# A change to a kernel

A Trainium2 kernel in Tile for eight cores. Each change is traced through the code before it is run; then its result is given, and at the end why.

## The inputs

From the reference program:

~~~python
kernel_name = 'mk_xattn_ffn_d1_seqx_r4_38bf6c'
~~~

The reference program's inputs, by name, type and shape, before any split over the cores:

~~~text
x: bfloat16 [4, 1024, 256]
ctx_1024: bfloat16 [4, 154, 256]
L0_xattn_Wq: bfloat16 [256, 256]
L0_xattn_Wk: bfloat16 [256, 256]
L0_xattn_Wv: bfloat16 [256, 256]
L0_xattn_Wp: bfloat16 [256, 256]
L0_xattn_bp: bfloat16 [256]
L0_xattn_ln_g: bfloat16 [16]
L0_xattn_ln_b: bfloat16 [16]
L0_ffn_W_gate_router: bfloat16 [256, 8]
L0_ffn_expert_bias: bfloat16 [8]
L0_ffn_Wg: bfloat16 [8, 256, 192]
L0_ffn_Wu: bfloat16 [8, 256, 192]
L0_ffn_Wd: bfloat16 [8, 192, 256]
L0_ffn_Wg_s: bfloat16 [256, 192]
L0_ffn_Wu_s: bfloat16 [256, 192]
L0_ffn_Wd_s: bfloat16 [192, 256]
~~~

## The kernel

This version passes the check below.

~~~python
import contextlib
import numpy as np
from concourse import mybir
import concourse.bass as bass
F16 = mybir.dt.float16
BF = mybir.dt.bfloat16
F32 = mybir.dt.float32
I32 = mybir.dt.int32
A = mybir.ActivationFunctionType
OP = mybir.AluOpType
AX = mybir.AxisListType
NK = 154
NR = NK - 128
H = 256
GU = 768
WE = GU + 512
def input_shard_spec():
    return {
        "x": (("core_a", "core_b"), "hbm", None),
        "ctx_1024": (("core_a", "core_b"), None, None),
    }
def _constants():
    c = {}
    eye = np.eye(128)
    blk = np.kron(np.eye(8), np.ones((16, 16))) / 16.0
    p = np.arange(128)
    c["ident"] = eye
    c["center"] = eye - blk
    c["quad"] = (p[:, None] // 32 == np.arange(4)[None, :]).astype(np.float64)
    c["par"] = ((p[:, None] // 16) % 2 == np.arange(2)[None, :]).astype(np.float64)
    c["one"] = (p[:, None] % 32 == 16 - 16 * np.arange(2)[None, :]).astype(np.float64)
    c["desc"] = np.tile(8.0 - np.arange(8), (128, 1))
    c["blk"] = blk
    c["ones"] = np.ones((128, 128))
    onesm = np.zeros((128, 2, 32))
    onesr = np.zeros((128, 2, 128))
    for q in range(2):
        onesm[:, q, 16 * q : 16 * q + 16] = 1
        for j in range(4):
            onesr[32 * j : 32 * j + NR, q, 32 * j + 16 * q : 32 * j + 16 * q + 16] = 1
    c["onesm"] = onesm.reshape(128, 64)
    c["onesr"] = onesr.reshape(128, 256)
    off, parts, o = {}, [], 0
    for k, v in c.items():
        off[k] = (o, v.shape[1])
        o += v.shape[1]
        parts.append(v)
    return np.concatenate(parts, 1).astype(np.float16), off
def kernel(tc, ins, outs):
    nc = tc.nc
    ctab, coff = _constants()
    cdram = nc.inline_tensor(ctab, name="ctab")
    x_d = ins["x"][0]
    ctx_d = ins["ctx_1024"][0]
    g = lambda n: ins["L0_" + n]
    PE, ACT, DVE, POOL = nc.tensor, nc.scalar, nc.vector, nc.gpsimd
    E = mybir.EngineType
    with contextlib.ExitStack() as held:
        sb = held.enter_context(tc.sbuf_pool(name="sb", bufs=1))
        ps = held.enter_context(tc.psum_pool(name="ps", bufs=1))
        T = lambda shape, dt, name: sb.tile(shape, dt, name=name)
        R = lambda shape, dt, name, bufs=2: sb.tile(shape, dt, name=name, tag=name, bufs=bufs)
        big = [ps.tile([128, 2, 512], F32, name=f"big{i}") for i in range(2)]
        one = [ps.tile([128, 512], F32, name=f"one{i}") for i in range(4)]
        turns = {"big": 0, "m": 0}
        banks = lambda i: (big[i][:, 0, :], big[i][:, 1, :]) if i < 2 else (one[2][:], one[3][:])
        def nextbig():
            turns["big"] += 1
            return big[turns["big"] % 2]
        def nextm():
            turns["m"] += 1
            return one[2 + turns["m"] % 2]
        w3 = lambda t, n: t[:].rearrange("p (a b) -> p a b", b=n)
        cst = T([128, ctab.shape[1]], F16, "cst")
        def C(name, lo=0, hi=None):
            o, w = coff[name]
            return cst[:, o + lo : o + (w if hi is None else hi)]
        x = T([128, 4, 256], BF, "x")
        cx = T([77, 2, 256], BF, "cx")
        wq = T([128, 2, 256], BF, "wq")
        wk = T([128, 2, 256], BF, "wk")
        wv = T([128, 2, 256], BF, "wv")
        wp = T([128, 2, 256], BF, "wp")
        gb = T([128, 2], BF, "gb")
        gr = T([1, 32], BF, "gr")
        bp = T([1, 256], BF, "bp")
        wr = T([128, 2, 8], BF, "wr")
        eb = T([128, 8], BF, "eb")
        we = T([128, 9, WE], BF, "we")
        wgu = we[:, :, 0:GU].rearrange("p e (c f) -> p e c f", c=2)
        wd = we[:, :, GU:WE].rearrange("p e (c f) -> p e c f", c=2)
        w2 = lambda n: g(n)[:].rearrange("(c p) d -> p c d", p=128)
        ks = lambda w: w.rearrange("(c p) f -> p c f", p=128)
        s1 = coff["blk"][0]
        xd = x_d.rearrange("(h p t) d -> p h t d", h=2, t=2)
        nc.sync.dma_start(out=cst[:, :s1], in_=cdram[:, :s1])
        nc.scalar.dma_start(out=wq[:], in_=w2("xattn_Wq"))
        nc.gpsimd.dma_start(out=cx[:], in_=ctx_d[:, :].rearrange("(p k) d -> p k d", k=2))
        nc.sync.dma_start(out=x[:, 0:2, :], in_=xd[:, 0])
        nc.scalar.dma_start(out=wk[:], in_=w2("xattn_Wk"))
        nc.sync.dma_start(out=x[:, 2:4, :], in_=xd[:, 1])
        nc.sync.dma_start(out=gr[:, 0:16], in_=g("xattn_ln_g")[:].unsqueeze(0))
        nc.sync.dma_start(out=gr[:, 16:32], in_=g("xattn_ln_b")[:].unsqueeze(0))
        ACT.preload_act_table_set("natural_log_exp_and_others")
        with nc.allow_non_contiguous_dma(reason="16 layer-norm scales, one per partition"):
            nc.gpsimd.dma_start(
                out=gb[:, 0:1], in_=g("xattn_ln_g")[:].unsqueeze(0).unsqueeze(2).broadcast_to([8, 16, 1])
            )
            nc.gpsimd.dma_start(
                out=gb[:, 1:2], in_=g("xattn_ln_b")[:].unsqueeze(0).unsqueeze(2).broadcast_to([8, 16, 1])
            )
        nc.sync.dma_start(out=cst[:, s1:], in_=cdram[:, s1:])
        nc.sync.dma_start(out=wv[:], in_=w2("xattn_Wv"))
        nc.sync.dma_start(out=wp[:], in_=w2("xattn_Wp"))
        nc.sync.dma_start(out=bp[:], in_=g("xattn_bp")[:].unsqueeze(0))
        nc.sync.dma_start(out=wr[:], in_=ks(g("ffn_W_gate_router")[:]))
        nc.sync.dma_start(out=eb[:], in_=g("ffn_expert_bias")[:].partition_broadcast(128))
        nc.sync.dma_start(out=wgu[:, 8, :, 0:192], in_=ks(g("ffn_Wg_s")[:]))
        nc.sync.dma_start(out=wgu[:, 8, :, 192:256], in_=ks(g("ffn_Wu_s")[:, 128:192]))
        nc.sync.dma_start(out=wgu[:, 8, :, 256:384], in_=ks(g("ffn_Wu_s")[:, 0:128]))
        nc.sync.dma_start(out=wd[:, 8, 0, :], in_=g("ffn_Wd_s")[0:128, :])
        nc.sync.dma_start(out=wd[0:64, 8, 1, :], in_=g("ffn_Wd_s")[128:192, :])
        for e in range(8):
            nc.sync.dma_start(out=wgu[:, e, :, 0:192], in_=ks(g("ffn_Wg")[e]))
            nc.sync.dma_start(out=wgu[:, e, :, 192:256], in_=ks(g("ffn_Wu")[e][:, 128:192]))
            nc.sync.dma_start(out=wgu[:, e, :, 256:384], in_=ks(g("ffn_Wu")[e][:, 0:128]))
        nc.sync.dma_start(out=wd[:, 0:8, 0, :], in_=g("ffn_Wd")[:, 0:128, :].rearrange("e p d -> p e d"))
        nc.sync.dma_start(out=wd[0:64, 0:8, 1, :], in_=g("ffn_Wd")[:, 128:192, :].rearrange("e p d -> p e d"))
        warm = T([128, 512], F16, "warm")
        DVE.memset(warm[:], 0.0)
        def keep_warm(n, bank=None):
            for _ in range(n):
                PE.matmul(bank or big[0][:, 1, :], warm[:, 0:128], warm[:], start=True, stop=True)
        keep_warm(5)
        eps = T([128, 1], F32, "eps")
        DVE.memset(eps[:], 1e-5)
        mhalf = T([128, 2], F32, "mhalf")
        DVE.memset(mhalf[:], -0.5)
        ctxT = T([128, 2, 160], BF, "ctxT")
        krem = T([128, 2, 2, 4, 32], F16, "krem")
        vm = T([128, 2, 8, 2, 16], F16, "vm")
        vr = T([128, 2, 2, 4, 2, 16], F16, "vr")
        h1s, h0s, sgs = (
            [[T([128, w], F16, f"{n}_{h}{i}") for i in range(3)] for h in range(2)]
            for n, w in (("h1", H), ("h0", H), ("sg", 512))
        )
        yss = [T([128, 256], F32, f"ys_{i}") for i in range(2)]
        for t in (ctxT, krem, vm, vr, *h1s[0], *h1s[1]):
            DVE.memset(t[:], 0.0)
        ident, center, quad, desc = C("ident"), C("center"), C("quad"), C("desc")
        msk = T([128, 2, 2], F32, "msk_par")
        gq = T([128, 2, 2], F32, "gq")
        bk = T([128, 2], F32, "bk")
        ebf = T([128, 8], F32, "ebf")
        def turn(src, mat, name, copy, dt=F16):
            dst = T([128, 2, 256], dt, name)
            pt = w3(nextm(), 256)
            for cc in range(2):
                for oc in range(2):
                    PE.matmul(
                        pt[:, cc, oc * 128 : oc * 128 + 128], src[:, oc, cc * 128 : cc * 128 + 128], mat,
                        start=True, stop=True,
                    )
            copy(dst[:], pt)
            return dst
        stx = T([128, 4, 6], F32, "stx")
        mvx = T([128, 4, 2], F32, "mvx")
        evx = T([128, 4, 1], BF, "evx")
        xT = T([128, 2, 2, H], F16, "xT")
        px = big[1][:].rearrange("p h (c t) -> p h c t", c=2)
        qh = [T([128, 2, 2, H], F16, f"qh{h}") for h in range(2)]
        qn = [T([128, 2, H], F16, f"qn{h}") for h in range(2)]
        ql = [T([128, 2, H], F32, f"ql{h}") for h in range(2)]
        qr = [T([128, 2, H], F32, f"qr{h}") for h in range(2)]
        qsq = [T([128, 2, H], BF, f"qsq{h}") for h in range(2)]
        xc = T([128, 4, 256], F16, "xc")
        def turn_x(h):
            for t in range(2):
                for cc in range(2):
                    PE.matmul(
                        big[1][:, h, cc * H + t * 128 : cc * H + t * 128 + 128],
                        xc[:, 2 * h + t, cc * 128 : cc * 128 + 128], ident, start=True, stop=True,
                    )
        def xstats(h):
            ts, hs = (2 * h, 2 * h + 1), slice(2 * h, 2 * h + 2)
            for t in ts:
                DVE.bn_stats(stx[:, t, :], x[:, t, :])
            for t in ts:
                DVE.bn_aggr(mvx[:, t, :], stx[:, t, :])
            for t in ts:
                DVE.tensor_scalar(xc[:, t, :], x[:, t, :], mvx[:, t, 0:1], None, OP.subtract)
            POOL.tensor_scalar(evx[:, hs], mvx[:, hs, 1:2], 1e-5, 1e-5, OP.add, OP.mult)
        def q_matmul(h, pq):
            for oc in range(2):
                for cc in range(2):
                    PE.matmul(
                        pq[:, oc, :], wqT[:, cc, oc * 128 : oc * 128 + 128], xT[:, h, cc, :],
                        start=(cc == 0), stop=(cc == 1),
                    )
        def q_eps(h, pqv):
            for t in range(2):
                PE.matmul(
                    pqv[:, :, t * 128 : t * 128 + 128], evx[:, 2 * h + t, :].broadcast_to([128, 128]),
                    ident.unsqueeze(1).broadcast_to([128, 2, 128]), start=(t == 0), stop=False, skip_group_check=True,
                )
        def q_var(h, pqv):
            PE.matmul(pqv, C("blk"), qsq[h][:], start=False, stop=True, skip_group_check=True)
        def q_scale(h, c, pq):
            DVE.tensor_tensor(qn[h][:, c], pq[:, c], qr[h][:, c], OP.mult)
            for par in range(2):
                (DVE, POOL)[par].tensor_scalar(
                    qh[h][:, par, c], qn[h][:, c], gq[:, 0, par : par + 1], gq[:, 1, par : par + 1], OP.mult, OP.add
                )
        gsq = T([1, 32], F32, "gsq")
        lim = T([1, 4], F32, "lim")
        unsafe = T([1, 1], I32, "unsafe")
        ksq = T([128, 2, 160], BF, "ksq")
        kl = T([128, 2, 160], F32, "kl")
        kr = T([128, 2, 160], F32, "kr")
        kn = T([128, 2, 160], F16, "kn")
        kp = T([128, 2, 2, 160], F16, "kp")
        half = lambda t: w3(t, H)
        pq0, pqv0, pq1, pqv1 = half(one[0]), half(one[1]), half(one[3]), half(one[1])
        pk = one[2][:, 0:320].rearrange("p (a b) -> p a b", b=160)
        pkv = one[3][:, 0:320].rearrange("p (a b) -> p a b", b=160)
        ptc = one[1][:, 0:308].rearrange("p (c k m) -> p c k m", c=2, k=2)
        wvT = T([128, 2, 256], BF, "wvT")
        wpT = T([128, 2, 256], BF, "wpT")
        ctxR = T([128, 2, 4, 32], BF, "ctxR")
        pv, pvr = one[2][:, 0:256], one[2][:, 256:512]
        def turn_w(src, dst, bank, copy):
            pt = w3(bank, 256)
            for cc in range(2):
                for oc in range(2):
                    PE.matmul(
                        pt[:, cc, oc * 128 : oc * 128 + 128], src[:, oc, cc * 128 : cc * 128 + 128], ident,
                        start=True, stop=True,
                    )
            copy(dst[:], pt)
        held.enter_context(tc.manual_schedule(engines={E.PE, E.Activation, E.DVE, E.Pool}))
        POOL.tensor_copy(msk[:, 0, :], C("par"))
        POOL.tensor_copy(msk[:, 1, :], C("one"))
        for i in range(2):
            POOL.tensor_tensor(gq[:, i, :], msk[:, 0, :], gb[:, i : i + 1].broadcast_to([128, 2]), OP.mult)
        turns["m"] = 0
        wqT = turn(wq, center, "wqT", ACT.copy)
        keep_warm(1)
        wkT = turn(wk, center, "wkT", ACT.copy)
        xstats(0)
        for cc in range(2):
            for kc in range(2):
                PE.matmul(
                    ptc[:, cc, kc, :], cx[:, kc, cc * 128 : cc * 128 + 128], ident[0:77, 0:77],
                    start=True, stop=True,
                )
        DVE.tensor_copy(ctxT[:, :, 0:NK], ptc.rearrange("p c k m -> p c (k m)"))
        POOL.tensor_copy(ctxR[:], ctxT[:, :, 128:160].unsqueeze(2).broadcast_to([128, 2, 4, 32]))
        turn_x(0)
        ACT.copy(xT[:, 0], px[:, 0])
        for oc in range(2):
            for cc in range(2):
                PE.matmul(
                    pk[:, oc, :], wkT[:, cc, oc * 128 : oc * 128 + 128], ctxT[:, cc, :],
                    start=(cc == 0), stop=(cc == 1),
                )
        ACT.activation(ksq[:], pk, A.Square)
        keep_warm(1)
        xstats(1)
        q_matmul(0, pq0)
        ACT.activation(qsq[0][:], pq0, A.Square)
        turn_x(1)
        PE.matmul(pkv, C("blk"), ksq[:], start=True, stop=True)
        ACT.activation(kl[:], pkv, A.Ln, bias=eps[:])
        q_eps(0, pqv0)
        q_var(0, pqv0)
        ACT.activation(kr[:], kl[:], A.Exp, scale=-0.5)
        ACT.activation(ql[0][:], pqv0, A.Ln)
        ACT.activation(qr[0][:], ql[0][:], A.Exp, scale=-0.5)
        DVE.tensor_tensor(gsq[:], gr[:], gr[:], OP.mult)
        POOL.tensor_tensor(bk[:], gq[:, 1, :], msk[:, 1, :], OP.add)
        DVE.tensor_copy(xT[:, 1], px[:, 1])
        DVE.tensor_reduce(lim[:, 0:1], gsq[:, 0:16], AX.X, OP.max)
        DVE.tensor_reduce(lim[:, 1:2], gsq[:, 16:32], AX.X, OP.add)
        POOL.tensor_scalar(lim[:, 2:3], lim[:, 0:1], 16.0, lim[:, 1:2], OP.mult, OP.add)
        POOL.tensor_scalar(lim[:, 3:4], lim[:, 2:3], 75.0, None, OP.is_le)
        POOL.tensor_scalar(unsafe[:], lim[:, 3:4], -1.0, 1.0, OP.mult, OP.add)
        DVE.tensor_tensor(kn[:], pk, kr[:], OP.mult)
        for par in range(2):
            (DVE, POOL)[par].tensor_scalar(
                kp[:, par], kn[:], gq[:, 0, par : par + 1], bk[:, par : par + 1], OP.mult, OP.add
            )
        q_matmul(1, pq1)
        q_eps(1, pqv1)
        ACT.activation(qsq[1][:], pq1, A.Square)
        turn_w(wv, wvT, big[0][:, 0, :], ACT.copy)
        q_var(1, pqv1)
        for cc in range(2):
            PE.matmul(pv, ctxT[:, cc, 0:128], wvT[:, cc, :], start=(cc == 0), stop=(cc == 1))
        for cc in range(2):
            PE.matmul(pvr, ctxR[:, cc], wvT[:, cc, :], start=(cc == 0), stop=(cc == 1), skip_group_check=True)
        q_scale(0, 0, pq0)
        flag = nc.values_load(
            unsafe[0:1, 0:1], engines=[E.PE, E.DVE], min_val=0, max_val=1,
            skip_runtime_bounds_check_because="a comparison's result",
        )
        def keys_rest(c):
            for par in range(2):
                POOL.tensor_tensor(
                    krem[:, par, c, :, 0:NR],
                    kp[:, par, c, 128:NK].unsqueeze(1).broadcast_to([128, 4, NR]),
                    quad.unsqueeze(2).broadcast_to([128, 4, NR]),
                    OP.mult,
                )
        mneg = T([128, 4, 2, 16], F16, "mneg")
        mx = T([128, 4], F32, "mx")
        def shift(h, cs):
            with tc.If(flag > 0):
                for t in range(2):
                    for c in cs:
                        for par in range(2):
                            DVE.memset(mneg[:], 0.0)
                            for jj in range(2):
                                s = big[1][:, 1, :]
                                for u in range(2):
                                    r = slice(64 * jj + 32 * u, 64 * jj + 32 * u + 32)
                                    PE.matmul(
                                        s[:, u * H : u * H + NK], qh[h][r, par, c, t * 128 : t * 128 + 128],
                                        kp[r, par, c, 0:NK], start=True, stop=True,
                                    )
                                DVE.tensor_reduce(
                                    mx[:, 2 * jj : 2 * jj + 2], s.rearrange("p (a b) -> p a b", b=H)[:, :, 0:NK], AX.X, OP.max
                                )
                            DVE.tensor_scalar(mneg[:, :, 1 - par, 0], mx[:], -1.0, None, OP.mult)
                            PE.matmul(big[1][:, 1, 0:128], mneg[:], ident, start=True, stop=True)
                            qs = qh[h][:, par, c, t * 128 : t * 128 + 128]
                            DVE.tensor_tensor(qs, big[1][:, 1, 0:128], qs, OP.add)
        x2 = T([128, 4, 256], F32, "x2")
        hT = T([128, 2, 2, H], F16, "hT")
        po, psm = [one[c][:, 0:H] for c in range(2)], [one[c][:, H : 2 * H] for c in range(2)]
        rs = [T([128, 2, H], F32, f"rs{h}") for h in range(2)]
        oT = [T([128, 2, H], F16, f"oT{h}") for h in range(2)]
        def scores(h, c, jj):
            s = one[2] if jj == 2 else nextbig()
            if jj == 2:
                p = R([128, 1, 2 * H], BF, "pr_", 3)
                for par in range(2):
                    PE.matmul(
                        s[:, par * H : par * H + H], krem[:, par, c], qh[h][:, par, c, :], start=True, stop=True
                    )
                ACT.activation(p[:, 0, :], s[:], A.Exp, scale=0.5)
            else:
                p = R([128, 2, 2 * H], BF, "p", 6)
                for par in range(2):
                    for u in range(2):
                        j = 2 * jj + u
                        r = slice(32 * j, 32 * j + 32)
                        PE.matmul(
                            s[:, u, par * H : par * H + H], kp[r, par, c, 0:128], qh[h][r, par, c, :],
                            start=True, stop=True,
                        )
                ACT.activation(p[:], s[:], A.Exp, scale=0.5)
            return p
        def values(c, pa, pb):
            for dst, w in ((psm, "onesm"), (po, None)):
                for par in range(2):
                    for j in range(4):
                        r = slice(32 * j, 32 * j + 32)
                        lw = vm[:, par, 4 * c + j] if w is None else C("onesm", 32 * par, 32 * par + 32)
                        PE.matmul(
                            dst[c][r, :], lw, (pa, pb)[j // 2][:, j % 2, par * H : par * H + H],
                            start=(dst is psm and par == 0), stop=False, skip_group_check=True,
                            tile_position=(0, 32 * j),
                        )
        def values_rest(c, p):
            for dst, w in ((psm, "onesr"), (po, None)):
                for par in range(2):
                    lw = vr[:, par, c] if w is None else C("onesr", 128 * par, 128 * par + 128)
                    PE.matmul(
                        dst[c], lw, p[:, 0, par * H : par * H + H], start=False, stop=(par == 1),
                        skip_group_check=True,
                    )
        def normalise(h, c):
            if (h, c) in ((0, 0), (0, 1)):
                DVE.reciprocal(rs[h][:, c, :], psm[c])
            else:
                ls = T([128, H], F32, f"ls{h}{c}")
                ACT.activation(ls[:], psm[c], A.Ln)
                ACT.activation(rs[h][:, c, :], ls[:], A.Exp, scale=-1.0)
        def weigh(h, c):
            DVE.tensor_tensor(oT[h][:, c, :], po[c], rs[h][:, c, :], OP.mult)
        def place_v():
            v4 = pv.rearrange("p (cj q d) -> p cj q d", q=2, d=16)
            vr5 = pvr.rearrange("p (c j q d) -> p c j q d", c=2, j=4, q=2)
            for par in range(2):
                DVE.tensor_copy(vm[:, par, :, par, :], v4[:, :, par, :])
            for c in range(2):
                for par in range(2):
                    DVE.tensor_tensor(
                        vr[:, par, c, :, par, :], vr5[:, c, :, par, :], quad.unsqueeze(2).broadcast_to([128, 4, 16]),
                        OP.mult,
                    )
        wts = T([128, 4, 8], F32, "wts")
        slw = T([128, 4, 8], F32, "slw")
        lst = [T([1, 16], I32, f"lst{h}") for h in range(2)]
        def proj_x(h, py):
            for t in range(2):
                PE.matmul(
                    py[:, t, :], C("ones")[0:1, :], bp[:], start=(t == 0), stop=False, skip_group_check=True
                )
                PE.matmul(py[:, t, :], ident, x[:, 2 * h + t, :], start=False, stop=False, skip_group_check=True)
        def proj(h, py, c):
            for t in range(2):
                PE.matmul(
                    py[:, t, :], oT[h][:, c, t * 128 : t * 128 + 128], wpT[:, c, :], start=False, stop=(c == 1),
                    skip_group_check=True,
                )
        B = lambda name, h, shape=(128, 2, 8), dt=F32: T(list(shape), dt, f"{name}{h}")
        st = [B("st", h, (128, 2, 6)) for h in range(2)]
        mv = [B("mv", h, (128, 2, 2)) for h in range(2)]
        rstd = [B("rstd", h, (128, 2, 1)) for h in range(2)]
        hh = [B("hh", h, (128, 2, 256), F16) for h in range(2)]
        nb = [B("nb", h, (128, 2, 1)) for h in range(2)]
        z, rz, sc, bs, top, mk = ([B(n, h) for h in range(2)] for n in ("z", "rz", "sc", "bs", "top", "mk"))
        act = [B("act", h, dt=F16) for h in range(2)]
        ws = [B("ws", h, (128, 2, 1)) for h in range(2)]
        key, srt = ([B(n, h, (128, 8)) for h in range(2)] for n in ("key", "srt"))
        hit = [B("hit", h, (1, 8)) for h in range(2)]
        eq = [B("eq", h, (128, 8, 8)) for h in range(2)]
        pw = [B("pw", h, (128, 2, 8, 8)) for h in range(2)]
        def norm_stats(h, py, t):
            DVE.bn_stats(st[h][:, t, :], py[:, t, :])
        def norm_scale(h):
            for t in range(2):
                DVE.bn_aggr(mv[h][:, t, :], st[h][:, t, :])
            DVE.tensor_scalar_add(rstd[h][:], mv[h][:, :, 1:2], 1e-5)
            POOL.tensor_tensor(rstd[h][:], rstd[h][:], mhalf[:].unsqueeze(2), OP.pow)
        def norm_apply(h, py, t, on_act):
            if not on_act:
                DVE.tensor_scalar(
                    hh[h][:, t, :], py[:, t, :], mv[h][:, t, 0:1], rstd[h][:, t, :], OP.subtract, OP.mult
                )
            else:
                DVE.scalar_tensor_tensor(nb[h][:, t, :], mv[h][:, t, 0:1], -1.0, rstd[h][:, t, :], OP.mult, OP.mult)
                ACT.activation(hh[h][:, t, :], py[:, t, :], A.Identity, bias=nb[h][:, t, :], scale=rstd[h][:, t, :])
        def norm_turn(h, bank):
            ph = bank.bitcast(F16)[:, 0:512].rearrange("p (c t) -> p c t", c=2)
            for t in range(2):
                for cc in range(2):
                    PE.transpose(ph[:, cc, t * 128 : t * 128 + 128], hh[h][:, t, cc * 128 : cc * 128 + 128], ident)
            (DVE.tensor_copy, ACT.copy)[h](hT[:, h], ph)
        def route_scores(h, bank):
            pr = bank[:, 0:16].rearrange("p (t e) -> p t e", t=2)
            for t in range(2):
                for cc in range(2):
                    PE.matmul(
                        pr[:, t, :], hT[:, h, cc, t * 128 : t * 128 + 128], wr[:, cc, :],
                        start=(t == 0 and cc == 0), stop=(cc == 1), skip_group_check=True,
                    )
            DVE.tensor_scalar(z[h][:], pr, 1e-6, -80.0, OP.add, OP.max)
            ACT.activation(sc[h][:], z[h][:], A.Silu)
            DVE.reciprocal(rz[h][:], z[h][:])
        def route_pick(h):
            DVE.tensor_tensor(sc[h][:], sc[h][:], rz[h][:], OP.mult)
            DVE.tensor_tensor(bs[h][:], sc[h][:], ebf[:].unsqueeze(1).broadcast_to([128, 2, 8]), OP.add)
            for t in range(2):
                DVE.max(top[h][:, t, :], bs[h][:, t, :])
            DVE.tensor_tensor(act[h][:], bs[h][:], top[h][:, :, 1:2].broadcast_to([128, 2, 8]), OP.is_ge)
        def route_list(h, bank):
            pc = bank[:, 256:264]
            for t in range(2):
                PE.matmul(pc, C("ones"), act[h][:, t, :], start=(t == 0), stop=(t == 1))
            POOL.tensor_tensor(mk[h][:], act[h][:], sc[h][:], OP.mult)
            DVE.scalar_tensor_tensor(key[h][:], pc, 0.5, desc, OP.is_gt, OP.mult)
            DVE.max(srt[h][:], key[h][:])
            DVE.tensor_scalar(lst[h][:, 0:8], srt[h][0:1, :], -float(WE), 8.0 * WE, OP.mult, OP.add)
            DVE.tensor_scalar(hit[h][:], srt[h][0:1, :], 0.5, None, OP.is_gt)
            with nc.allow_low_precision(reason="a count of at most eight"):
                DVE.tensor_reduce(lst[h][:, 8:9], hit[h][:], AX.X, OP.add)
        def route_weights(h):
            hs = slice(2 * h, 2 * h + 2)
            DVE.tensor_reduce(ws[h][:], mk[h][:], AX.X, OP.add)
            DVE.tensor_scalar_add(ws[h][:], ws[h][:], 1e-20)
            DVE.reciprocal(ws[h][:], ws[h][:])
            POOL.tensor_tensor(wts[:, hs, :], mk[h][:], ws[h][:].broadcast_to([128, 2, 8]), OP.mult)
            DVE.tensor_tensor(
                eq[h][:], srt[h][:].unsqueeze(2).broadcast_to([128, 8, 8]),
                desc.unsqueeze(1).broadcast_to([128, 8, 8]), OP.is_equal,
            )
            for t in range(2):
                POOL.tensor_tensor(
                    pw[h][:, t], eq[h][:], wts[:, 2 * h + t, :].unsqueeze(1).broadcast_to([128, 8, 8]), OP.mult
                )
        def route_slots(h):
            DVE.tensor_reduce(slw[:, 2 * h : 2 * h + 2, :], pw[h][:], AX.X, OP.add)
        mine = T([128, 4, 256], BF, "mine")
        nh, ny, nd = [0, 0], [0], [1]
        def gate_up(h, off, gu):
            x, y = banks(gu)
            for m in range(3):
                for cc in range(2):
                    lo = cc * 384 + m * 128
                    lw = wgu[:, 8, cc, m * 128 : m * 128 + 128] if off is None else flat[:, bass.ds(off + lo, 128)]
                    PE.matmul(
                        (x, x, y)[m][:, (m % 2) * H : (m % 2) * H + H], lw, hT[:, h, cc, :],
                        start=(cc == 0), stop=(cc == 1), skip_group_check=True,
                    )
            i = nh[h] % 3
            nh[h] += 1
            ACT.activation(sgs[h][i][:], x, A.Silu)
            return off, x, y, sgs[h][i], h0s[h][i], h1s[h][i]
        def hidden(off, x, y, sg, h0, h1):
            DVE.tensor_tensor(h0[:], y[:, 0:H], sg[:, 0:H], OP.mult)
            DVE.tensor_tensor(h1[0:64, :], x[64:128, H : 2 * H], sg[0:64, H : 2 * H], OP.mult)
            return off, h0, h1
        def shared_down(h, py, off, h0, h1):
            for t in range(2):
                tt = slice(t * 128, t * 128 + 128)
                PE.matmul(py[:, t, :], h0[:, tt], wd[:, 8, 0, :], start=False, stop=False, skip_group_check=True)
                PE.matmul(py[:, t, :], h1[:, tt], wd[:, 8, 1, :], start=False, stop=True, skip_group_check=True)
            ACT.copy(x2[:, 2 * h : 2 * h + 2, :], py)
        def down(h, j, off, h0, h1, last=False):
            nd[0] += 1
            pd = w3(one[nd[0] % 2], 256)
            ws = [flat[:, bass.ds(off + GU + 256 * c, 256)] for c in range(2)]
            for t in range(2):
                tt = slice(t * 128, t * 128 + 128)
                PE.matmul(pd[:, t, :], h0[:, tt], ws[0], start=(t == 0), stop=False, skip_group_check=True)
                PE.matmul(pd[:, t, :], h1[:, tt], ws[1], start=False, stop=True, skip_group_check=True)
            for t in range(2):
                tt = 2 * h + t
                xt = x2[:, tt, :]
                dst = mine[:, tt, :] if last else xt
                if last or t == 0:
                    DVE.scalar_tensor_tensor(dst, pd[:, t, :], slw[:, tt, j : j + 1], xt, OP.mult, OP.add)
                else:
                    ys = yss[ny[0] % 2]
                    ny[0] += 1
                    ACT.activation(ys[:], pd[:, t, :], A.Copy, scale=slw[:, tt, j : j + 1])
                    POOL.tensor_tensor(dst, ys[:], xt, OP.add)
        flat = we[:].rearrange("p e f -> p (e f)")
        def offset(h, j):
            return nc.values_load(
                lst[h][0:1, j : j + 1], engines=[E.PE], min_val=0, max_val=8 * WE,
                skip_runtime_bounds_check_because="at most eight experts are active, the first two always",
            )
        def more(h, n, j, prev, gu):
            with tc.If(n > j) as cmp:
                cur = gate_up(h, offset(h, j), gu[j % 2])
                cur = (j, *hidden(*cur))
                down(h, *prev)
                if j < 7:
                    more(h, n, j + 1, cur, gu)
                else:
                    down(h, *cur, last=True)
            with cmp.Else():
                down(h, *prev, last=True)
        def number(h):
            return nc.values_load(
                lst[h][0:1, 8:9], engines=[E.PE, E.Activation, E.DVE, E.Pool], min_val=2, max_val=8,
                skip_runtime_bounds_check_because="between two and eight experts are active",
            )
        py0, py1 = w3(one[3], 256), w3(one[2], 256)
        every = T([128, 2, 8, 512], BF, "every")
        cc = held.enter_context(tc.collective(replica_groups=[list(range(8))], shared_outs=[every[:]], sems=2))
        shift(0, [0])
        p00 = scores(0, 0, 0)
        q_scale(0, 1, pq0)
        keys_rest(0)
        p01 = scores(0, 0, 1)
        ACT.activation(ql[1][:], pqv1, A.Ln)
        ACT.activation(qr[1][:], ql[1][:], A.Exp, scale=-0.5)
        shift(0, [1])
        place_v()
        pr0 = scores(0, 0, 2)
        keys_rest(1)
        p10 = scores(0, 1, 0)
        for c in range(2):
            q_scale(1, c, pq1)
        POOL.tensor_copy(ebf[:], eb[:])
        POOL.memset(wd[64:128, :, 1, :], 0.0)
        p11 = scores(0, 1, 1)
        keep_warm(1, one[1][:])
        shift(1, [0, 1])
        values(0, p00, p01)
        values_rest(0, pr0)
        normalise(0, 0)
        pr1 = scores(0, 1, 2)
        turn_w(wp, wpT, one[3], DVE.tensor_copy)
        keep_warm(1, one[1][:])
        q00 = scores(1, 0, 0)
        q01 = scores(1, 0, 1)
        weigh(0, 0)
        values(1, p10, p11)
        values_rest(1, pr1)
        normalise(0, 1)
        qr0 = scores(1, 0, 2)
        q10 = scores(1, 1, 0)
        proj_x(0, py0)
        proj(0, py0, 0)
        weigh(0, 1)
        values(0, q00, q01)
        values_rest(0, qr0)
        q11 = scores(1, 1, 1)
        proj(0, py0, 1)
        normalise(1, 0)
        qr1 = scores(1, 1, 2)
        norm_stats(0, py0, 0)
        norm_stats(0, py0, 1)
        norm_scale(0)
        weigh(1, 0)
        values(1, q10, q11)
        values_rest(1, qr1)
        normalise(1, 1)
        norm_apply(0, py0, 0, False)
        norm_apply(0, py0, 1, False)
        proj_x(1, py1)
        proj(1, py1, 0)
        keep_warm(1)
        norm_turn(0, big[1][:, 0, :])
        weigh(1, 1)
        route_scores(0, big[1][:, 1, :])
        proj(1, py1, 1)
        sha = gate_up(0, None, 0)
        norm_stats(1, py1, 0)
        norm_stats(1, py1, 1)
        keep_warm(2, one[1][:])
        route_pick(0)
        norm_scale(1)
        route_list(0, one[0])
        keep_warm(2, one[1][:])
        sha = hidden(*sha)
        norm_apply(1, py1, 1, True)
        norm_apply(1, py1, 0, False)
        route_weights(0)
        oa = [offset(0, 0)]
        a0 = gate_up(0, oa[0], 1)
        oa += [offset(0, j) for j in range(1, 4)]
        norm_turn(1, one[0][:])
        shared_down(0, py0, *sha)
        a0 = (0, *hidden(*a0))
        a1 = gate_up(0, oa[1], 0)
        route_scores(1, one[1])
        route_slots(0)
        a2 = gate_up(0, oa[2], 1)
        a1 = (1, *hidden(*a1))
        route_pick(1)
        down(0, *a0)
        shb = gate_up(1, None, 0)
        a2 = (2, *hidden(*a2))
        route_list(1, one[1])
        down(0, *a1)
        a3 = gate_up(0, oa[3], 1)
        shb = hidden(*shb)
        route_weights(1)
        down(0, *a2)
        shared_down(1, py1, *shb)
        ob = [offset(1, j) for j in range(4)]
        b0 = gate_up(1, ob[0], 0)
        a3 = (3, *hidden(*a3))
        route_slots(1)
        n0 = number(0)
        b1 = gate_up(1, ob[1], 1)
        b0 = (0, *hidden(*b0))
        more(0, n0, 4, a3, (0, 2))
        od = outs[0][:].rearrange("b (r h p t) d -> p h (b r) (t d)", r=2, h=2, t=2)
        def send(h):
            cc.remote_dma_broadcast_einops(
                every[:, h], mine[:, 2 * h : 2 * h + 2, :].rearrange("p t d -> p (t d)"), remote_sem=cc.sems[h],
                repeat="R p f -> S p R f",
            )
            cc.wait_inc(cc.sems[h], 16, acquire=[every[:, h]])
        def store(h, engines):
            for k, eng in enumerate(engines):
                w = 8 // len(engines)
                rr = slice(k * w, k * w + w)
                eng.dma_start(out=od[:, h, rr], in_=every[:, h, rr])
        with tc.manual_schedule(engines={E.Pool, E.SP}):
            send(0)
            store(0, (nc.sync, nc.sync))
            b2 = gate_up(1, ob[2], 0)
            b1 = (1, *hidden(*b1))
            down(1, *b0)
            b3 = gate_up(1, ob[3], 1)
            b2 = (2, *hidden(*b2))
            down(1, *b1)
            n1 = number(1)
            b3 = (3, *hidden(*b3))
            down(1, *b2)
            more(1, n1, 4, b3, (0, 2))
            send(1)
            store(1, (nc.sync, nc.scalar))
~~~

## The check

Each version is built for the chip and then run in the instruction-level simulator with its race detector on. The run must end, and the outputs must be finite and agree with the reference within bounds. A version can fail by a data race, a semaphore race, a deadlock, NaN or inf, wrong values, a read of memory that it has not written, or a refusal by the build. The simulator fills memory that was never written with NaN and refuses most reads of bytes that still belong to an earlier tile. Tile gives a tile its slot at its first write; tiles of one tag take their slots in the order in which the code first writes them, while other ready work may be reordered; a deadlock over slots is found when the kernel is built.

## Change 1, to the kernel above

~~~diff
--- before.py
+++ after.py
@@ -2,6 +2,7 @@
 import numpy as np
 from concourse import mybir
 import concourse.bass as bass
+from concourse.libnrt import PhysicalAddress, get_dma_mask_from_physical, logical_to_physical_core_id
 F16 = mybir.dt.float16
 BF = mybir.dt.bfloat16
 F32 = mybir.dt.float32
@@ -664,11 +665,17 @@
         more(0, n0, 4, a3, (0, 2))
         od = outs[0][:].rearrange("b (r h p t) d -> p h (b r) (t d)", r=2, h=2, t=2)
         def send(h):
-            cc.remote_dma_broadcast_einops(
-                every[:, h], mine[:, 2 * h : 2 * h + 2, :].rearrange("p t d -> p (t d)"), remote_sem=cc.sems[h],
-                repeat="R p f -> S p R f",
-            )
-            cc.wait_inc(cc.sems[h], 16, acquire=[every[:, h]])
+            for arm in tc.SwitchCoreId([E.Pool]):
+                rank = arm.logical % 8
+                chip = [logical_to_physical_core_id(arm.logical - rank + r, arm.node_id_4) for r in range(8)]
+                masks = [get_dma_mask_from_physical(c, chip[0]) for c in chip]
+                to = PhysicalAddress.from_phys(chip[0], node_id=arm.node_id_4)
+                cc.remote_dma(
+                    every[:, h, rank, :], mine[:, 2 * h : 2 * h + 2, :].rearrange("p t d -> p (t d)"),
+                    remote_sem=cc.sems[h], pid=to.pnc, routing_id=to.rid, dma_engine_mask=masks[rank],
+                )
+                if rank == 0:
+                    cc.wait_inc(cc.sems[h], sum(m.bit_count() for m in masks), acquire=[every[:, h]])
         def store(h, engines):
             for k, eng in enumerate(engines):
                 w = 8 // len(engines)
~~~

### Trace

1. The diff, hunk by hunk.
   - Hunk 1 imports `PhysicalAddress`, `get_dma_mask_from_physical` and `logical_to_physical_core_id`. It touches no memory.
   - Hunk 2 rewrites the body of `send(h)`. It touches the remote destination inside `every` ([128, 2, 8, 512] BF), the source `mine[:, 2h:2h+2, :]`, the semaphore `cc.sems[h]`, the count that is waited for, and the control flow on Pool (`tc.SwitchCoreId([E.Pool])`).
   - `store(h, engines)` stands unchanged below it. So do the pools, tags, PSUM banks and the compute code.

2. Does each new name have a definition? `E.Pool` comes from `E = mybir.EngineType`. `cc` at that point is the collective from `cc = held.enter_context(tc.collective(...))`. The name `cc` is also a loop variable inside helpers such as `turn`, `gate_up` and `proj`. Those are function locals, but the kernel body itself has `for cc in range(2):` three times: around `ptc`, and twice around `pv` and `pvr`. All of these are written before `cc = held.enter_context(...)`, and no loop in the body uses the name afterwards. `send` closes over `cc` and so finds the collective.

3. Shapes of the transfer. The source `mine[:, 2*h : 2*h + 2, :].rearrange("p t d -> p (t d)")` is [128, 512] BF. The destination `every[:, h, rank, :]` is [128, 512] BF.
   - For h = 0, rank 0 it is bytes 0 to 1023 of each partition of `every`.
   - For rank 3 it is bytes 3072 to 4095; for rank 7 it is 7168 to 8191.
   - For h = 1 each of these starts 8192 bytes later.
   
   The eight ranks' pieces are disjoint and fill `every[:, h]` exactly. The order of slots, rank r in slot r, fits `"R p f -> S p R f"` and the `(b r)` order of `od`. On the core that receives them the values would land in the right places.

4. Which core receives? Run the arms by hand.
   - Logical 0: `rank` = 0, `chip` lists logical 0 to 7 as physical cores, and `to` is built from `chip[0]`.
   - Logical 3: `rank` = 3; `arm.logical - rank + r` is again 0 to 7, so `chip[0]` is again core 0.
   - Logical 7: the same list, the same `to`.
   
   Every arm passes `pid=to.pnc, routing_id=to.rid` from that one `to`. There is one `cc.remote_dma` per arm and no loop over destinations. Per half, core 0 therefore receives eight pieces, and cores 1 to 7 receive none. The removed call had `S` in its output pattern, with `repeat="R p f -> S p R f"`, and every core waited for its own full `every[:, h]`.

5. Does the wait on core 0 match the increments? The removed wait was for 16. The new one is `sum(m.bit_count() for m in masks)`, where `masks[r]` is the mask that rank r's arm passes as `dma_engine_mask=masks[rank]`. If each participating engine posts one increment, the sum is the total from the eight senders, and no part of the senders can reach it without the rest. The Trainium skill's page on DMA says that each participating engine's last descriptor is a strongly ordered +1 which lands only after that engine's data, and that only the full count means all data landed. The mask widths and the way the builder turns a mask into increments are left out of the printed lines, so this rests there. Each half has its own semaphore, `cc.sems[0]` or `cc.sems[1]`, and each is waited on once, so the halves cannot fill each other's count.

6. What of the waits on the other cores? `if rank == 0:` encloses `cc.wait_inc(...)`. In the arms of ranks 1 to 7 Pool issues the remote DMA and leaves the arm. Their `cc.sems[h]` receives nothing, since nothing is sent to them, and nothing there waits on it. No core waits for a count that never comes, so a hang does not follow from these lines.

7. Is the source ready and left alone? `mine[:, tt, :]` is written by DVE in `down(..., last=True)` for tt = 2h and 2h+1. `send(0)` stands after `more(0, ...)`, `send(1)` after `more(1, ...)`. The second half of the work writes `mine[:, 2:4]`, which is disjoint from the half 0 source `mine[:, 0:2]`. The dependency on the source operand is Tile's to carry, and the operand names the same bytes as before.

8. Now the reader of `every`. `store` has `eng.dma_start(out=od[:, h, rr], in_=every[:, h, rr])` with no condition on the core. For h = 0, `engines` has two entries, so w = 4 and `rr` is 0:4, then 4:8; both transfers go on `nc.sync`. For h = 1 the same slices go on `nc.sync` and `nc.scalar`. On core 0 the bytes have come from eight senders and the acquire covers them.

   On core 5, who writes `every[:, 0, 0:4]`? The search through the kernel: `every = T([128, 2, 8, 512], BF, "every")` only makes the tile; no memset touches it; it appears as `shared_outs`, as a remote destination, in the `acquire=` of `cc.wait_inc` and as the store's input. The remote destination now lies on core 0 alone, so core 5's own piece, slot 5, does not land in core 5's `every` either. All 4096 elements per half per partition are unwritten there, and the same holds on cores 1 to 7.

9. What does that read give? `every` has a name of its own in a pool with `bufs=1`, so the bytes are not another tile's left-overs. They hold the simulator's fill, which is NaN. The store copies them into `outs[0]` of that core. Both halves are affected, on any schedule.

10. Could these outputs go unseen? `od` covers the full `(b r)` range of eight on every core, and the passing version filled it whole on every core. Whether the check compares each core's output or only the first core's is not in the printed lines. If only core 0's were looked at, steps 3 and 5 leave it right. The check does state that outputs must be finite, and seven cores' stores write NaN.

11. Weighing. The certain fault is the unconditional `store` on cores 1 to 7 of an `every` that nothing fills. It is met at `store(0, ...)`, shows as NaN in an output, and comes before any question about the mask count, which is only possible. A report of the same read as unwritten memory is the next likely form, since the fill is what the read returns. A pass remains possible only if the other cores' outputs are not examined. The forecast is NaN in the outputs.

Verdict before the run: it produces NaN or inf (chance of passing: 23 in 100).

### Result

The version read memory that it had not written, or went out of bounds.

~~~text
concourse.bass_interp.WorkerFailure: Worker process crashed during simulation: 7 (exit code 1)
Worker 7 raised RuntimeError: Attempt to read data for sbuf tensor every_393 (id: 126) accessed memory that's uninitialized
~~~

## Why change 1 failed

Another version passed the same check. Against the failing version:

~~~diff
--- before.py
+++ after.py
@@ -127,6 +127,7 @@
             nc.sync.dma_start(out=wgu[:, e, :, 256:384], in_=ks(g("ffn_Wu")[e][:, 0:128]))
         nc.sync.dma_start(out=wd[:, 0:8, 0, :], in_=g("ffn_Wd")[:, 0:128, :].rearrange("e p d -> p e d"))
         nc.sync.dma_start(out=wd[0:64, 0:8, 1, :], in_=g("ffn_Wd")[:, 128:192, :].rearrange("e p d -> p e d"))
+        pid = nc.sync.partition_id()
         warm = T([128, 512], F16, "warm")
         DVE.memset(warm[:], 0.0)
         def keep_warm(n, bank=None):
@@ -676,14 +677,13 @@
                 )
                 if rank == 0:
                     cc.wait_inc(cc.sems[h], sum(m.bit_count() for m in masks), acquire=[every[:, h]])
-        def store(h, engines):
-            for k, eng in enumerate(engines):
-                w = 8 // len(engines)
-                rr = slice(k * w, k * w + w)
-                eng.dma_start(out=od[:, h, rr], in_=every[:, h, rr])
+        def store(h):
+            with tc.If(pid == 0):
+                for rr in (slice(0, 4), slice(4, 8)):
+                    nc.sync.dma_start(out=od[:, h, rr], in_=every[:, h, rr])
         with tc.manual_schedule(engines={E.Pool, E.SP}):
             send(0)
-            store(0, (nc.sync, nc.sync))
+            store(0)
             b2 = gate_up(1, ob[2], 0)
             b1 = (1, *hidden(*b1))
             down(1, *b0)
@@ -695,4 +695,4 @@
             down(1, *b2)
             more(1, n1, 4, b3, (0, 2))
             send(1)
-            store(1, (nc.sync, nc.scalar))
+            store(1)
~~~

The read of `every` in `store` is the fault. In `send(h)` every arm builds `to` from `chip[0]`, and there is one `cc.remote_dma` per arm, so all eight pieces of a half land on the rank 0 core. The removed `remote_dma_broadcast_einops` was a push to every receiver, which is what protected the same `store` lines in the first kernel.

`store` still runs `eng.dma_start(out=od[:, h, rr], in_=every[:, h, rr])` on all cores. Cores 1 to 7 have no writer of `every`: the tile is only declared, with no memset. A settled rule of the tool lets them get that far: arms may announce different totals, and the join pads the others up to the largest. So worker 7's store is released and reads bytes never written, as "Attempt to read data for sbuf tensor every_393" says. The message does not name the DMA; likely it is one of `store(0, ...)`.

The repair's `pid = nc.sync.partition_id()` and `with tc.If(pid == 0):` confine the read to the core that was filled, which cures it. On a chip the other seven cores would copy stale SBUF into `outs[0]`; whether anything uses those copies, or whether they share memory, the printed code does not say. Not run.

The trace in hindsight. The cause was reached, at step 8, which finds no writer of `every` on cores 1 to 7; step 4 prepared it. The form was missed.

Step 9: "The store copies them into `outs[0]`" is false: the simulator stopped at the read, so no NaN was reported in an output. Steps 10 and 11 repeat this, and step 11 ranks the reported form second.

Step 2: "three times" is false: `for cc in range(2):` stands four times in the body, for `ptc`, `pk`, `pv` and `pvr`. It also names `proj` among the helpers that use `cc` as a loop variable, which is false: `proj` loops over `t` and takes `c` as an argument.

Step 6: "nothing there waits on it" is false: the stores after the join wait for the largest count on every core, and the join's padding meets it. Its conclusion, no hang, holds.

On step 10's doubt: the repaired version, which passed, stores on core 0 alone, so the check needs no store from cores 1 to 7. Step 5 rested on mask widths not printed.

To carry over. When a broadcast is replaced by sends to one core, list for each other core who still writes the receive buffer, and check that every unconditional reader of it is confined to the core that receives.
